# A change to a kernel

A Trainium2 kernel in Tile. Each change is traced through the code before it is run; then its result is given, and at the end why.

## The reference

~~~python
import numpy as np
import jax
import jax.numpy as jnp
def _softmax(x, axis=-1):
    return jax.nn.softmax(x, axis=axis)
def _gelu(x):
    return jax.nn.gelu(x, approximate=True)
def _silu(x):
    return jax.nn.silu(x)
def _sigmoid(x):
    return jax.nn.sigmoid(x)
def _layernorm(x, axis=-1, eps=1e-05):
    m = jnp.mean(x, axis=axis, keepdims=True)
    v = jnp.var(x, axis=axis, keepdims=True)
    return (x - m) / jnp.sqrt(v + eps)
def _scatter_add(tgt, idx, src, axis=0):
    return tgt.at[idx].add(src)
def _segment_sum(src, seg, n):
    return jax.ops.segment_sum(src, seg, n)
kernel_name = 'mk_flamingo_gated_d1_seqx_r2_88a314'
def setup_inputs(seed: int=0):
    np.random.seed(seed)
    _w = jnp.asarray
    def _rec_inputs():
        import jax
        import jax.numpy as jnp
        _rk = jax.random.key(seed)
        x = 7.22e-05 + 1 * jax.random.normal(jax.random.fold_in(_rk, 1), (4, 2048, 512), jnp.float32)
        _lenS = 2048 - jax.random.randint(jax.random.fold_in(_rk, 7), (4,), 0, max(1, 2048 // 4) + 1, jnp.int32)
        _lenS2 = 128 - jax.random.randint(jax.random.fold_in(_rk, 8), (4,), 0, max(1, 128 // 4) + 1, jnp.int32)
        _ctx_1024P = jax.random.normal(jax.random.fold_in(_rk, 11), (4, 16, 512), jnp.float32)
        _ctx_1024c = jax.random.dirichlet(jax.random.fold_in(_rk, 511), 0.3 * jnp.ones((16,), jnp.float32), (4, 128))
        _ctx_1024t = jnp.einsum('bsk,bkd->bsd', _ctx_1024c, _ctx_1024P)
        _ctx_1024t = _ctx_1024t * jax.lax.rsqrt(jnp.mean(jnp.square(_ctx_1024t)) + 1e-12) * 0.953939
        ctx_1024 = -1.52775e-05 + 0.999936 * (_ctx_1024t + 0.3 * jax.random.normal(jax.random.fold_in(_rk, 611), (4, 128, 512), jnp.float32))
        _g = jax.random.normal(jax.random.fold_in(_rk, 9001), (2, 1), jnp.float32)
        _g = jnp.sign(_g) * jnp.maximum(jnp.abs(_g), 1.0) + (_g == 0) * 1.0
        g_xattn = _g[0]
        g_ffn = _g[1]
        return (x, ctx_1024, g_xattn, g_ffn)
    x, ctx_1024, g_xattn, g_ffn = _rec_inputs()
    def _L0_xattn_setup():
        import jax, jax.numpy as jnp
        import numpy as np
        HIDDEN = 512
        key = jax.random.key(seed)
        ks = jax.random.split(key, 8)
        s = 1.0 / np.sqrt(HIDDEN)
        return {'query': jax.random.normal(ks[0], (8, 512, HIDDEN), dtype=jnp.float32), 'ref': jax.random.normal(ks[1], (8, 2048, HIDDEN), dtype=jnp.float32), 'Wq': jax.random.normal(ks[2], (HIDDEN, HIDDEN), dtype=jnp.float32) * s, 'bq': jax.random.normal(ks[3], (HIDDEN,), dtype=jnp.float32) * s, 'Wk': jax.random.normal(ks[4], (HIDDEN, HIDDEN), dtype=jnp.float32) * s, 'bk': jax.random.normal(ks[5], (HIDDEN,), dtype=jnp.float32) * s, 'Wv': jax.random.normal(ks[6], (HIDDEN, HIDDEN), dtype=jnp.float32) * s, 'bv': jax.random.normal(ks[7], (HIDDEN,), dtype=jnp.float32) * s}
    _L0_xattn_all = _L0_xattn_setup()
    _L0_xattn_in = {k: v for k, v in _L0_xattn_all.items() if k in ('Wq', 'bq', 'Wk', 'bk', 'Wv', 'bv')}
    del _L0_xattn_all
    def _L0_ffn_setup():
        import jax, jax.numpy as jnp
        import numpy as np
        D_MODEL = 512
        D_FF = 2048
        NUM_EXPERTS = 8
        B, N = (16, 512)
        key = jax.random.key(seed)
        ks = jax.random.split(key, 7)
        s_in = 1.0 / np.sqrt(D_MODEL)
        s_ff = 1.0 / np.sqrt(D_FF)
        return {'x': jax.random.normal(ks[0], (B, N, D_MODEL), dtype=jnp.float32), 'Wr': jax.random.uniform(ks[1], (D_MODEL, NUM_EXPERTS), jnp.float32, -s_in, s_in), 'br': jax.random.uniform(ks[2], (NUM_EXPERTS,), jnp.float32, -s_in, s_in), 'W1': jax.random.uniform(ks[3], (NUM_EXPERTS, D_MODEL, D_FF), jnp.float32, -s_in, s_in), 'b1': jax.random.uniform(ks[4], (NUM_EXPERTS, D_FF), jnp.float32, -s_in, s_in), 'W2': jax.random.uniform(ks[5], (NUM_EXPERTS, D_FF, D_MODEL), jnp.float32, -s_ff, s_ff), 'b2': jax.random.uniform(ks[6], (NUM_EXPERTS, D_MODEL), jnp.float32, -s_ff, s_ff)}
    _L0_ffn_all = _L0_ffn_setup()
    _L0_ffn_in = {k: v for k, v in _L0_ffn_all.items() if k in ('Wr', 'br', 'W1', 'b1', 'W2', 'b2')}
    del _L0_ffn_all
    return {'x': x, 'ctx_1024': ctx_1024, 'g_xattn': g_xattn, 'g_ffn': g_ffn, 'L0_xattn_Wq': _L0_xattn_in['Wq'], 'L0_xattn_bq': _L0_xattn_in['bq'], 'L0_xattn_Wk': _L0_xattn_in['Wk'], 'L0_xattn_bk': _L0_xattn_in['bk'], 'L0_xattn_Wv': _L0_xattn_in['Wv'], 'L0_xattn_bv': _L0_xattn_in['bv'], 'L0_ffn_Wr': _L0_ffn_in['Wr'], 'L0_ffn_br': _L0_ffn_in['br'], 'L0_ffn_W1': _L0_ffn_in['W1'], 'L0_ffn_b1': _L0_ffn_in['b1'], 'L0_ffn_W2': _L0_ffn_in['W2'], 'L0_ffn_b2': _L0_ffn_in['b2']}
def reference(x, ctx_1024, g_xattn, g_ffn, L0_xattn_Wq, L0_xattn_bq, L0_xattn_Wk, L0_xattn_bk, L0_xattn_Wv, L0_xattn_bv, L0_ffn_Wr, L0_ffn_br, L0_ffn_W1, L0_ffn_b1, L0_ffn_W2, L0_ffn_b2):
    import jax
    import jax.numpy as jnp
    def _L0_xattn_ref(query, ref, Wq, bq, Wk, bk, Wv, bv):
        import jax, jax.numpy as jnp
        import numpy as np
        HIDDEN = 512
        norm_fact = 1.0 / np.sqrt(HIDDEN).astype(np.float32)
        Q = query @ Wq + bq
        K = ref @ Wk + bk
        V = ref @ Wv + bv
        scores = jnp.einsum('bqh,bkh->bqk', Q, K)
        attn = jax.nn.softmax(scores, axis=-1) * norm_fact
        return jnp.einsum('bqk,bkh->bqh', attn, V)
    def _L0_ffn_ref(x, Wr, br, W1, b1, W2, b2):
        import jax, jax.numpy as jnp
        import numpy as np
        D_MODEL = 512
        D_FF = 2048
        NUM_EXPERTS = 8
        B, N = (16, 512)
        scores = jnp.einsum('bh,he->be', x.mean(axis=1), Wr) + br
        top1 = jnp.argmax(scores, axis=-1)
        w1 = W1[top1]
        c1 = b1[top1]
        w2 = W2[top1]
        c2 = b2[top1]
        h = jax.nn.relu(jnp.einsum('bnh,bhf->bnf', x, w1) + c1[:, None, :])
        out = jnp.einsum('bnf,bfh->bnh', h, w2) + c2[:, None, :]
        return out
    x = x + jnp.tanh(g_xattn[0]) * _L0_xattn_ref(_layernorm(x, axis=-1), ctx_1024, L0_xattn_Wq, L0_xattn_bq, L0_xattn_Wk, L0_xattn_bk, L0_xattn_Wv, L0_xattn_bv)
    x = x + jnp.tanh(g_ffn[0]) * _L0_ffn_ref(_layernorm(x, axis=-1), L0_ffn_Wr, L0_ffn_br, L0_ffn_W1, L0_ffn_b1, L0_ffn_W2, L0_ffn_b2)
    return x
_drawn_inputs = setup_inputs
def setup_inputs(seed=0):
    import zlib
    import numpy as np
    out = dict(_drawn_inputs(seed))
    spreads = {}
    factors = {'L0_xattn_bq': 22.725,
     'L0_xattn_bk': 64.0,
     'L0_xattn_bv': 38.444,
     'L0_ffn_b1': 5.918,
     'L0_ffn_b2': 4.733}
    for name, (base, spread) in spreads.items():
        noise = np.random.default_rng([zlib.crc32(name.encode()), seed]).standard_normal(out[name].shape)
        drawn = base * np.exp(spread * noise) if base else spread * noise
        out[name] = jnp.asarray(drawn.astype(out[name].dtype))
    for name, factor in factors.items():
        out[name] = (out[name] * factor).astype(out[name].dtype)
    return out
~~~

## The kernel

This version passes the check below. Parts that the changes do not touch are left out, as marked.

~~~python
from contextlib import ExitStack
import numpy as np
import concourse.bacc as bacc
import concourse.bass as bass
import concourse.tile as tile
from concourse import mybir
from concourse.bass_utils import run_bass_kernel_spmd
from concourse.masks import make_identity
F32 = mybir.dt.float32
I32 = mybir.dt.int32
AF = mybir.ActivationFunctionType
ALU = mybir.AluOpType
AX = mybir.AxisListType
PSUM = bass.MemoryType.PSUM
# ... lines 15 to 26 stand in the diff
        return v.reshape(-1, P).T
    return {
        "x": x,
        "xT": x.reshape(B, NB, P, 4, KC, P).transpose(0, 1, 5, 4, 3, 2),
        "cxT": cx.reshape(B, -1, KC, P).transpose(3, 0, 2, 1),
        "g_x": i["g_xattn"],
        "g_f": i["g_ffn"],
        "WqT": inner(i["L0_xattn_Wq"].T),
        "Wk": inner(i["L0_xattn_Wk"]),
        "Wv": inner(i["L0_xattn_Wv"]),
        "bqk": np.concatenate([columns(i["L0_xattn_bq"]), columns(i["L0_xattn_bk"])], 1),
# ... lines 38 to 46 stand in the diff
    nc = tc.nc
    B, N, H = x.shape
    S = cxT.shape[3]
    E, FF = W1.shape[0], b1.shape[2] * P
# ... lines 51 to 58 stand in the diff
    const = pool("const", 1)
    small = pool("small", 2)
    dram = pool("dram", 1, space=DRAM)
    def rows(t, b, blk):
        return t[b, blk * TB : (blk + 1) * TB, :].rearrange("(p s) h -> p s h", s=4)
    ident = const.tile([P, P], F32, name="ident")
    make_identity(nc, ident)
# ... lines 66 to 68 left out
    gf = const.tile([P, 1], F32, name="gf")
    wr = const.tile([P, KC, E], F32, name="wr")
    brb = const.tile([P, E], F32, name="brb")
    cq = const.tile([P, B * S], F32, name="cq")
    bqk_t = const.tile([P, 2 * KC], F32, name="bqk_t")
    with nc.allow_non_contiguous_dma(reason="small constants"):
        nc.scalar.dma_start(gx, g_x.partition_broadcast(P))
        nc.scalar.dma_start(gf, g_f.partition_broadcast(P))
        nc.scalar.dma_start(bqk_t, bqk)
        nc.scalar.dma_start(brb, br.partition_broadcast(P))
        nc.scalar.dma_start(wr, Wr)
    nc.scalar.activation(gx, gx, AF.Tanh)
    nc.scalar.activation(gf, gf, AF.Tanh)
    nc.vector.tensor_scalar(gx, gx, float(1.0 / np.sqrt(H).astype(np.float32)), None, ALU.mult)
    iota_e = const.tile([P, E], F32, name="iota_e")
# ... lines 84 to 100 stand in the diff
        xt = xp.tile([P, 4, H], F32, tag="x", name=f"x_{b}_{blk}")
        nc.sync.dma_start(xt, rows(x, b, blk))
        yield
        def statistics():
            mv = small.tile([P, 4, 2], F32, tag="mv", name="mv", bufs=4)
            for t in range(4):
                st = small.tile([P, 6], F32, tag="st", name="st", bufs=4)
                nc.vector.bn_stats(st, xt[:, t, :])
                nc.vector.bn_aggr(mv[:, t, :], st)
                if t % 2:
                    yield
            rstd = small.tile([P, 4], F32, tag="rstd", name="rstd", bufs=4)
            ve = small.tile([P, 4], F32, tag="ve", name="ve", bufs=4)
            nc.vector.tensor_scalar(ve, mv[:, :, 1], EPS, None, ALU.add)
            nc.gpsimd.tensor_tensor(rstd, ve, mhalf, ALU.pow)
            return mv, rstd
        _, rstd = yield from statistics()
        psc = ps_a.tile([P, 4, S], F32, tag="pa", name="psc")
        sc = wk.tile([P, 4, S], F32, tag="wk", name="sc")
        for t in range(4):
# ... lines 121 to 129 left out
            if t % 2:
                yield
        nmax = small.tile([P, 4], F32, tag="nmax", name="nmax", bufs=4)
        ssum = small.tile([P, 4], F32, tag="ssum", name="ssum", bufs=4)
        nc.vector.tensor_reduce(nmax, sc, AX.X, ALU.max, negate=True)
        for t in range(4):
            nc.scalar.activation(
                sc[:, t, :], sc[:, t, :], AF.Exp,
                bias=nmax[:, t : t + 1], accum_out=ssum[:, t : t + 1],
            )
        coef = small.tile([P, 4], F32, tag="coef", name="coef", bufs=4)
        nc.vector.reciprocal(coef, ssum)
        nc.vector.tensor_scalar(coef, coef, gx, None, ALU.mult)
        yield
        pp = ps_t.tile([P, TB], F32, tag="pt", name="pp")
        for t in range(4):
            nc.tensor.transpose(pp[:, t * P : (t + 1) * P], sc[:, t, :], ident)
        pT = wk.tile([P, TB], F32, tag="wk", name="pT")
        nc.scalar.copy(pT, pp)
        yield
        for t in range(4):
            pav = ps_a.tile([P, H], F32, tag="pa", name="pav")
            nc.tensor.matmul(pav, lhsT=pT[:, t * P : (t + 1) * P], rhs=Vb, start=True, stop=True)
# ... lines 153 to 164 stand in the diff
                bias=shift[:, t : t + 1], scale=rstd[:, t : t + 1],
            )
            if t % 2:
# ... lines 168 to 174 stand in the diff
                nc.tensor.transpose(
                    pt[:, t * P : (t + 1) * P], z[:, t, kc * P : (kc + 1) * P], ident
                )
            nc.scalar.activation(
                zT[:, kc, :], pt, AF.Copy, accum_out=zsum[b][:, kc, blk : blk + 1]
            )
            if kc % 2:
                yield
        nc.sync.dma_start(z2d[b, blk], zT)
        yield
# ... lines 185 to 192 stand in the diff
        M0 = sp.tile([P, KC, S], F32, name="M0")
        V0 = sp.tile([P, H], F32, name="V0")
        MV[0] = (M0, V0)
        ctxT0 = sp.tile([P, 1, KC, S], F32, name="ctxT0")
        ctxTr = sp.tile([P, B - 1, KC, S], F32, name="ctxTr")
        w = {name: sp.tile([P, KC, H], F32, name=f"w{name}") for name in ("k", "q", "v")}
        nc.sync.dma_start(ctxT0, cxT[:, 0:1])
        nc.sync.dma_start(w["k"], Wk)
        nc.sync.dma_start(w["q"], WqT)
        bvb = sp.tile([P, H], F32, name="bvb")
        with nc.allow_non_contiguous_dma(reason="bias"):
            nc.scalar.dma_start(bvb, bv.partition_broadcast(P))
        bqb = sp.tile([P, KC, P], F32, name="bqb")
        nc.vector.tensor_copy(bqb, bqk_t[:, 0:KC].unsqueeze(2).to_broadcast([P, KC, P]))
        streams = [attention(0, blk, pools) for blk in range(NBLK)]
        next(streams[0])
        nc.sync.dma_start(w["v"], Wv)
        nc.sync.dma_start(ctxTr, cxT[:, 1:B])
        for m in range(KC):
            st = small.tile([P, 6], F32, tag="st", name="st", bufs=4)
            mq = small.tile([P, 2], F32, tag="mq", name="mq", bufs=2)
# ... lines 214 to 218 left out
        def keys(cT, n, KT, M, pc_out):
# ... lines 220 to 238 left out
            pc = ps_k.tile([P, n * S], F32, tag="pk", name="pc")
            for m in range(KC):
                nc.tensor.matmul(
                    pc, lhsT=bqb[:, m, :], rhs=KT[:, m, :], start=m == 0, stop=m == KC - 1
                )
            nc.scalar.copy(pc_out, pc)
        def values(cT, V):
            pv = ps_k.tile([P, H], F32, tag="pk", name="pv")
# ... lines 247 to 250 left out
            nc.vector.tensor_tensor(V, pv, bvb, ALU.add)
        KT0 = sp.tile([P, KC, S], F32, name="KT0")
        keys(ctxT0, 1, KT0, lambda kc: M0[:, kc : kc + 1, :], cq[:, 0:S])
        values(ctxT0[:, 0], V0)
        live = list(streams)
        skew = 4
        step = 0
        while any(live):
            for i, g in enumerate(live):
                if g is not None and step >= skew * i and next(g, StopIteration) is StopIteration:
                    live[i] = None
            step += 1
        KTr = sp.tile([P, KC, (B - 1) * S], F32, name="KTr")
        Ms = sp.tile([P, B - 1, KC, S], F32, name="Ms")
        keys(ctxTr, B - 1, KTr, lambda kc: Ms[:, :, kc, :], cq[:, S : B * S])
        Vs = sp.tile([P, B - 1, H], F32, name="Vs")
        for b in range(1, B):
            values(ctxTr[:, b - 1], Vs[:, b - 1, :])
            nc.scalar.dma_start(Md[b], Ms[:, b - 1, :, :])
# ... lines 270 to 295 stand in the diff
        for kc in range(KC):
            nc.tensor.matmul(
                pr, lhsT=zb[:, kc, :], rhs=wr[:, kc, :], start=kc == 0, stop=kc == KC - 1
            )
        sc = small.tile([P, E], F32, tag="rsc", name="rsc")
        nc.vector.tensor_tensor(sc, pr, brb, ALU.add)
        top = small.tile([P, 1], F32, tag="top", name="top")
        nc.vector.tensor_reduce(top, sc, AX.X, ALU.max)
        key = small.tile([P, E], F32, tag="key", name="key")
        nc.vector.tensor_scalar(key, sc, top, float(E), ALU.is_lt, ALU.mult)
        nc.vector.tensor_tensor(key, key, iota_e, ALU.add)
        e = small.tile([P, 1], F32, tag="e", name="e")
        nc.vector.tensor_reduce(e, key, AX.X, ALU.min)
        ei = small.tile([P, 1], I32, tag="ei", name="ei")
# ... lines 310 to 568 stand in the diff
        nc.sync.dma_start(Mb, Md[b])
        nc.sync.dma_start(Vb, Vd[b])
        MV[b] = (Mb, Vb)
# ... lines 572 to 606 stand in the diff
    for name, a in layouts({k: np.asarray(v) for k, v in inputs.items()}).items():
        a = np.ascontiguousarray(a)
        arrays[f"in_{name}_dram"] = a
        args.append(
            nc.dram_tensor(
                f"in_{name}_dram", a.shape, mybir.dt.from_np(a.dtype), kind="ExternalInput"
# ... lines 613 to 615 left out
    args.append(nc.dram_tensor("out_0_dram", shape, F32, kind="ExternalOutput").ap())
# ... lines 617 to 621 left out
~~~

## The check

Each version is built for the chip and then run in the instruction-level simulator with its race detector on. The run must end, and the outputs must be finite and agree with the reference within bounds. A version can fail by a data race, a semaphore race, a deadlock, NaN or inf, wrong values, a read of memory that it has not written, or a refusal by the build. The simulator fills memory that was never written with NaN and refuses most reads of bytes that still belong to an earlier tile. Tile gives a tile its slot at its first write; tiles of one tag take their slots in the order in which the code first writes them, while other ready work may be reordered; a deadlock over slots is found when the kernel is built. The race detector takes semaphore waits and drains, with what follows from them, as order. Queue order serves between TensorE's matmuls and transposes, except in the row-tile case below; on another engine it does not order a compute instruction's write after an earlier compute instruction's read, whatever the distance. It also counts as data races, when nothing orders them, two engines on one PSUM bank and 32-partition quadrant, reads included; two matmuls from different row tiles of one tiling mode into one bank and quadrant; and two Pool instructions in which different Q7 cores both read or both write the same 16 partitions, the cores being counted from each operand's start partition. A wait on an engine's compute instruction covers its earlier compute instructions. Most reads of SBUF or PSUM bytes last written under another tensor's name are refused, padding included.

## Change 1, to the kernel above

~~~diff
--- before.py
+++ after.py
@@ -15,12 +15,25 @@
 DRAM = bass.MemoryType.DRAM
 P = 128
 EPS = 1e-5
+BLOCKS = ((0, 0), (1, 0), (1, 1), (0, 1))
+RIGHT = {1: 0, 2: 1, 3: 2, 7: 3, 4: 4, 5: 5, 6: 6}
+LEFT = {1: 0, 7: 1, 2: 2, 4: 3, 5: 4, 6: 5, 3: 6}
 def layouts(i):
     x, cx = i["x"], i["ctx_1024"]
     B, N, H = x.shape
     KC, NB = H // P, N // (4 * P)
     W1, W2 = i["L0_ffn_W1"], i["L0_ffn_W2"]
     E, _, FF = W1.shape
+    w1 = W1.reshape(E, 2, 2, P, 2, 2, 2, 2, P)
+    w2 = W2.reshape(E, 2, 2, 2, 2, P, 2, 2 * P)
+    w1 = np.stack(
+        [
+            np.stack([w1[:, j, v, :, :, l, m].transpose(0, 2, 3, 1, 4) for v, m in BLOCKS], 4)
+            for j, l in BLOCKS
+        ],
+        4,
+    )
+    w2 = np.stack([w2[:, :, j, :, :, :, l].transpose(0, 1, 2, 4, 3, 5) for j, l in BLOCKS], 4)
     def inner(w):
         return w.reshape(KC, P, -1).transpose(1, 0, 2)
     def columns(v):
@@ -38,9 +51,9 @@
         "bv": i["L0_xattn_bv"],
         "Wr": inner(i["L0_ffn_Wr"]),
         "br": i["L0_ffn_br"],
-        "W1": W1.reshape(E, 2, 2, P, 2, 4, 2 * P).transpose(0, 5, 1, 4, 3, 2, 6),
+        "W1": w1,
         "b1": i["L0_ffn_b1"].reshape(E, -1, P).transpose(0, 2, 1),
-        "W2": W2.reshape(E, 2, FF // 2 // P, P, 2, H // 2).transpose(0, 1, 4, 3, 2, 5),
+        "W2": w2,
         "b2": i["L0_ffn_b2"],
     }
 def flamingo(tc, ctx, x, xT, cxT, g_x, g_f, WqT, Wk, Wv, bqk, bv, Wr, br, W1, b1, W2, b2, out):
@@ -51,8 +64,8 @@
     KC, FC = H // P, FF // P
     TB = 4 * P
     NBLK = N // TB
-    NG = 4
-    F2, H2, T2_ = FF // 2, H // 2, TB // 2
+    NF = N // (2 * TB)
+    Q = 2 * P
     assert S == P and H == 512 and FF == 2048
     def pool(name, bufs, stack=ctx, **kw):
         return stack.enter_context(tc.tile_pool(name=name, bufs=bufs, **kw))
@@ -84,17 +97,24 @@
     ii = small.tile([P, E], I32, tag="iota", name="ii")
     nc.gpsimd.iota(ii, [[1, E]], base=0, channel_multiplier=0)
     nc.vector.tensor_copy(iota_e, ii)
-    x1d, z2d, Md, Vd = {}, {}, {}, {}
+    x1d, y1d, z2d, Md, Vd = {}, {}, {}, {}, {}
+    W1d, W2d = {}, {}
     for b in range(B):
         Md[b] = dram.tile([P, KC, S], F32, name=f"Md_{b}")
         Vd[b] = dram.tile([P, H], F32, name=f"Vd_{b}")
         for blk in range(NBLK):
             x1d[b, blk] = dram.tile([P, 4, H], F32, name=f"x1d_{b}_{blk}")
+            y1d[b, blk] = dram.tile([P, 4, H], F32, name=f"y1d_{b}_{blk}")
             z2d[b, blk] = dram.tile([P, KC, TB], F32, name=f"z2d_{b}_{blk}")
+        for fh in range(2):
+            for p in range(7):
+                W1d[b, fh, p] = dram.tile([P, 2, 7, P], F32, name=f"W1d_{b}_{fh}_{p}")
+            for p in range(3, 7):
+                W2d[b, fh, p] = dram.tile([P, 4, Q], F32, name=f"W2d_{b}_{fh}_{p}")
     zsum = {}
     MV = {}
     def attention(b, blk, pools):
-        xp, xTp, zp, zTp, wk, ps_t, ps_a = pools
+        xp, xTp, wk, ps_t, ps_a = pools
         Mb, Vb = MV[b]
         xTt = xTp.tile([P, KC, TB], F32, tag="xT", name=f"xT_{b}_{blk}")
         nc.sync.dma_start(xTt, xT[b, blk].rearrange("p c t q -> p c (t q)"))
@@ -153,12 +173,13 @@
             nc.vector.scalar_tensor_tensor(
                 xt[:, t, :], pav, coef[:, t : t + 1], xt[:, t, :], ALU.mult, ALU.add
             )
-            yield
-        nc.sync.dma_start(x1d[b, blk], xt)
+            if t % 2:
+                nc.sync.dma_start(x1d[b, blk][:, t - 1 : t + 1, :], xt[:, t - 1 : t + 1, :])
+            yield
         mv, rstd = yield from statistics()
         shift = small.tile([P, 4], F32, tag="shift", name="shift", bufs=4)
         nc.vector.scalar_tensor_tensor(shift, mv[:, :, 0], -1.0, rstd, ALU.mult, ALU.mult)
-        z = zp.tile([P, 4, H], F32, tag="z", name=f"z_{b}_{blk}")
+        z = xt
         for t in range(4):
             nc.scalar.activation(
                 z[:, t, :], xt[:, t, :], AF.Identity,
@@ -168,7 +189,7 @@
                 yield
         if blk == 0:
             zsum[b] = small.tile([P, KC, NBLK], F32, tag="zsum", name=f"zsum_{b}", bufs=2)
-        zT = zTp.tile([P, KC, TB], F32, tag="zT", name=f"zT_{b}_{blk}")
+        zT = xTp.tile([P, KC, TB], F32, tag="xT", name=f"zT_{b}_{blk}")
         for kc in range(KC):
             pt = ps_t.tile([P, TB], F32, tag="pt", name="pt")
             for t in range(4):
@@ -185,8 +206,7 @@
     with ExitStack() as first:
         sp = pool("setup", 1, first)
         pools = (
-            pool("x0", 4, first), pool("xT0", 3, first), pool("z0", 2, first),
-            pool("zT0", 2, first), pool("wk0", 6, first),
+            pool("x0", 4, first), pool("xT0", 5, first), pool("wk0", 6, first),
             pool("ps_t0", 3, first, space=PSUM), pool("ps_a0", 3, first, space=PSUM),
         )
         ps_k = pool("ps_k", 2, first, space=PSUM)
@@ -270,26 +290,26 @@
             nc.scalar.dma_start(Vd[b], Vs[:, b - 1, :])
     mvp = pool("mvp", 1)
     pools = (
-        pool("xp", 1), pool("xTp", 1), pool("zp", 1), pool("zTp", 1), pool("wk", 2),
-        pool("ps_t", 2, space=PSUM), pool("ps_a", 1, space=PSUM),
+        pool("xp", 1), pool("xTp", 1), pool("wk", 2),
+        pool("ps_t", 1, space=PSUM), pool("ps_a", 1, space=PSUM),
     )
-    ps_a = pools[6]
-    ps_f = pool("ps_f", 5, space=PSUM)
-    w1p = pool("w1p", 13)
-    w2p = pool("w2p", 1)
+    ps_a = pools[4]
+    ps_f = pool("ps_f", 6, space=PSUM)
+    w1p = pool("w1p", 5)
+    w2p = pool("w2p", 2)
+    stp = pool("stp", 1)
     hp = pool("hp", 1)
-    ztp = pool("ztp", 1)
-    sp = pool("sp", 1)
-    xrp = pool("xrp", 1)
-    tmp = pool("tmp", 2)
+    zp = pool("zp", 1)
+    xrp = pool("xrp", 2)
+    rp = pool("rp", 1)
+    cp_ = pool("cp", 4)
+    s7p = pool("s7p", 2)
     expert = {}
-    W2ops = {}
-    W1ops = {}
     def route(b):
         zm = small.tile([P, KC], F32, tag="zm", name="zm")
         nc.vector.tensor_reduce(zm, zsum[b], AX.X, ALU.add)
         nc.vector.tensor_scalar(zm, zm, 1.0 / N, None, ALU.mult)
-        zb = pools[4].tile([P, KC, P], F32, tag="wk", name="zb")
+        zb = pools[2].tile([P, KC, P], F32, tag="wk", name="zb")
         nc.vector.tensor_copy(zb, zm.unsqueeze(2).to_broadcast([P, KC, P]))
         yield
         pr = ps_a.tile([P, E], F32, tag="pa", name="pr")
@@ -310,259 +330,356 @@
         nc.vector.tensor_copy(ei, e)
         ev = nc.sync.value_load(ei[0:1, 0:1], min_val=0, max_val=E - 1)
         b1T = small.tile([P, FC], F32, tag="b1T", name="b1T", bufs=2)
-        b2g = small.tile([P, H], F32, tag="b2g", name="b2g", bufs=2)
-        with nc.allow_non_contiguous_dma(reason="biases"):
+        with nc.allow_non_contiguous_dma(reason="bias"):
+            nc.sync.dma_start(b1T, b1[bass.ds(ev, 1)].rearrange("e p c -> p (e c)"))
+        expert[b] = [ev, b1T, None]
+        yield
+    def bias2(b):
+        b2g = small.tile([P, H], F32, tag="b2g", name="b2g", bufs=1)
+        with nc.allow_non_contiguous_dma(reason="bias"):
+            nc.sync.dma_start(b2g, b2[bass.ds(expert[b][0], 1), :].to_broadcast([P, H]))
+        nc.gpsimd.tensor_tensor(b2g, b2g, gf.to_broadcast([P, H]), ALU.mult)
+        expert[b][2] = b2g
+    def outer_sums(eng, base, tt, ops=(0, 1, 2, 3)):
+        b11, b21, b22, b12 = (base[:, i] for i in range(4))
+        t4, t1, t2 = (tt[:, i] for i in range(3))
+        for i in ops:
+            o, l, r = ((t1, b12, b11), (t2, b22, t1), (t4, b21, t2), (b12, b22, b12))[i]
+            eng.tensor_tensor(o, l, r, ALU.subtract)
+            yield
+    def inner_sums(eng, b, fh, pc, src, lo, n, slot):
+        new = stp.tile([P, 3, 4, P], F32, tag="new", name="new")
+        b11, b21, b22, b12 = (src[:, lo : lo + n, i, :] for i in range(4))
+        t3, t4, t1, t2 = (new[:, 0:n, i, :] for i in range(4))
+        for o, l, r in ((t1, b12, b11), (t2, b22, t1), (t4, b21, t2), (t3, b22, b12)):
+            eng.tensor_tensor(o, l, r, ALU.subtract)
+            yield
+        for i in range(n):
+            d = W1d[b, fh, slot + i]
+            nc.sync.dma_start(d[:, pc, 0:3, :], src[:, lo + i, 0:3, :])
+            nc.sync.dma_start(d[:, pc, 3:7, :], new[:, i])
+    def w1_base(b, fh, pc, t):
+        nc.sync.dma_start(
+            t, W1[bass.ds(expert[b][0], 1), fh, pc].rearrange("e p o i c -> p (e o) i c")
+        )
+    def stage_w1(b, fh, eng):
+        for pc in range(2):
+            base = stp.tile([P, 4, 4, P], F32, tag="base", name="base")
+            tt = stp.tile([P, 3, 4, P], F32, tag="tt", name="tt")
+            w1_base(b, fh, pc, base)
+            yield
+            yield from outer_sums(eng, base, tt)
+            yield from inner_sums(eng, b, fh, pc, base, 0, 3, 0)
+            yield from inner_sums(eng, b, fh, pc, base, 3, 1, 3)
+            yield from inner_sums(eng, b, fh, pc, tt, 0, 3, 4)
+    def stage_w1_first(eng):
+        base = [hp.tile([P, 4, 4, P], F32, tag=f"h{i}", name=f"base{i}") for i in (11, 12)]
+        tt = [hp.tile([P, 3, 4, P], F32, tag=f"h{i}", name=f"tt{i}") for i in (21, 22)]
+        for pc in range(2):
+            w1_base(0, 0, pc, base[pc])
+        for m in (1, 2, 6, 7, 4, 5, 3):
+            i = RIGHT[m]
+            for pc in range(2):
+                if m == 6:
+                    yield from outer_sums(eng, base[pc], tt[pc])
+                src, lo = (base[pc], i) if i < 4 else (tt[pc], i - 4)
+                yield from inner_sums(eng, 0, 0, pc, src, lo, 1, i)
+    def stage_w2(b, fh, eng):
+        for kp in range(2):
+            base = stp.tile([P, 4, 2 * Q], F32, tag="base", name="base2")
+            tt = stp.tile([P, 3, 2 * Q], F32, tag="tt", name="tt2")
             nc.sync.dma_start(
-                b1T, b1[bass.ds(ev, 1)].rearrange("e p c -> p (e c)")
-            )
-            nc.sync.dma_start(b2g, b2[bass.ds(ev, 1), :].to_broadcast([P, H]))
-        nc.vector.tensor_scalar(b2g, b2g, gf, None, ALU.mult)
-        expert[b] = (ev, b1T, b2g)
-        yield
-    todo, late = [], []
-    def w1_load(n, i):
-        if n >= B * NBLK * NG:
+                base, W2[bass.ds(expert[b][0], 1), fh, kp].rearrange("e p o k c -> p (e o) (k c)")
+            )
+            yield
+            yield from outer_sums(eng, base, tt)
+            for p in range(3, 7):
+                src = base[:, 3] if p == 3 else tt[:, p - 4]
+                nc.sync.dma_start(
+                    W2d[b, fh, p][:, 2 * kp : 2 * kp + 2, :].rearrange("p k c -> p (k c)"), src
+                )
+    def stage(b, eng):
+        for fh in range(2):
+            yield from stage_w1(b, fh, eng)
+            yield from stage_w2(b, fh, eng)
+    ORDER = (1, 2, 6, 7, 4, 5, 3)
+    ORDER2 = (1, 7, 6, 2, 4, 5, 3)
+    NS = B * NF * 2
+    W1t, W2t = {}, {}
+    def w1_load(n):
+        s, i = divmod(n, 7)
+        if s >= NS:
             return
-        b, g = n // (NBLK * NG), n % NG
-        if b not in expert:
-            todo.append((n, i))
+        b, fh = s // (2 * NF), s % 2
+        for c in range(2):
+            t = w1p.tile([P, 7, P], F32, tag="w1", name="w1")
+            nc.sync.dma_start(t, W1d[b, fh, RIGHT[ORDER[i]]][:, c])
+            W1t[n, c] = t
+    def w2_load(n):
+        s, i = divmod(n, 14)
+        if s >= NS:
             return
-        ev = expert[b][0]
-        for j in range(2):
-            t = w1p.tile([P, 2, 2 * P], F32, tag="w1", name=f"w1_{i}{j}")
-            nc.sync.dma_start(t, W1[bass.ds(ev, 1), g, i, j].rearrange("e p c f -> p (e c) f"))
-            W1ops.setdefault(n, {})[i, j] = t
-    def flush():
-        again = list(todo)
-        todo.clear()
-        for n, i in again:
-            w1_load(n, i)
-        for n in late:
-            w1_combine(n)
-        late.clear()
-    def combine(eng, new, b11, b12, b21, b22):
-        t1, t2, t4 = new("t1"), new("t2"), new("t4")
-        eng.tensor_tensor(t1, b12, b11, ALU.subtract)
-        eng.tensor_tensor(t2, b22, t1, ALU.subtract)
-        eng.tensor_tensor(b12, b22, b12, ALU.subtract)
-        eng.tensor_tensor(t4, b21, t2, ALU.subtract)
-        return {1: b11, 2: b21, 3: b22, 4: t4, 5: t1, 6: t2, 7: b12}
-    def w1_combine(n):
-        if n >= B * NBLK * NG:
-            return
-        if n not in W1ops:
-            late.append(n)
-            return
-        q = W1ops[n]
-        W1ops[n] = combine(
-            nc.gpsimd, lambda nm: w1p.tile([P, 2, 2 * P], F32, tag="w1", name=f"w1{nm}"),
-            q[0, 0], q[0, 1], q[1, 0], q[1, 1],
-        )
-    def w2_load(b, i, j):
-        ev = expert[b][0]
-        t = w2p.tile([P, FC // 2, H2], F32, tag=f"w2_{i}{j}", name=f"w2_{i}{j}")
-        nc.sync.dma_start(
-            t, W2[bass.ds(ev, 1), i, j].rearrange("e p c h -> p (e c) h")
-        )
-        W2ops.setdefault(b, {})[i, j] = t
-    def w2_combine(b):
-        q = W2ops[b]
-        b11, b12, b21, b22 = q[0, 0], q[0, 1], q[1, 0], q[1, 1]
-        t1, t2, t4 = (
-            w2p.tile([P, FC // 2, H2], F32, tag=f"w2{nm}", name=f"w2{nm}")
-            for nm in ("t1", "t2", "t4")
-        )
-        W2ops[b] = {1: b11, 2: b21, 3: b22, 4: t4, 5: t1, 6: t2, 7: b12}
-        for c in range(0, FC // 2, 2):
-            s = slice(c, c + 2)
-            nc.gpsimd.tensor_tensor(t1[:, s], b12[:, s], b11[:, s], ALU.subtract)
-            nc.gpsimd.tensor_tensor(t2[:, s], b22[:, s], t1[:, s], ALU.subtract)
-            yield
-            nc.gpsimd.tensor_tensor(b12[:, s], b22[:, s], b12[:, s], ALU.subtract)
-            nc.gpsimd.tensor_tensor(t4[:, s], b21[:, s], t2[:, s], ALU.subtract)
-            yield
-    def chain(bank, left, right, cols, ks, fresh):
-        for c in range(cols):
+        b, fh, p = s // (2 * NF), s % 2, RIGHT[ORDER2[i % 7]]
+        t = w2p.tile([P, 4, Q], F32, tag="w2", name="w2")
+        if p < 3:
+            nc.sync.dma_start(
+                t.rearrange("p (a k) c -> p a k c", a=2),
+                W2[bass.ds(expert[b][0], 1), fh, :, :, p].rearrange(
+                    "e a p k c -> p (e a) k c"
+                ),
+            )
+        else:
+            nc.sync.dma_start(t, W2d[b, fh, p])
+        W2t[n] = t
+    def chain(bank, left, right, ks, fresh):
+        for c in range(2):
             for k in range(ks):
                 nc.tensor.matmul(
                     bank[:, c, :], lhsT=left(k, c), rhs=right(k, c),
-                    start=fresh and c == 0 and k == 0, stop=c == cols - 1 and k == ks - 1,
+                    start=fresh and c == 0 and k == 0, stop=c == 1 and k == ks - 1,
                     skip_group_check=True,
                 )
                 yield
-    def run(gen):
-        for _ in gen:
-            pass
     def bank(name):
-        return ps_f.tile([P, 2, 2 * P], F32, tag="pf", name=name)
-    def temp(name, bufs=None):
-        return tmp.tile([P, 2, 2 * P], F32, tag=name, name=name, bufs=bufs)
-    zleft = {}
-    def z_load(b, blk):
-        zt = ztp.tile([P, KC, TB], F32, tag="zt", name=f"zt_{b}_{blk}")
-        nc.sync.dma_start(zt, z2d[b, blk])
-        zleft[b, blk] = zt
-    def z_combine(b, blk):
-        zt = zleft[b, blk]
-        a11, a12 = zt[:, 0:2, 0:T2_], zt[:, 2:4, 0:T2_]
-        a21, a22 = zt[:, 0:2, T2_:TB], zt[:, 2:4, T2_:TB]
-        s1, s2, s4 = (sp.tile([P, 2, T2_], F32, tag=f"s{i}", name=f"s{i}") for i in (1, 2, 4))
-        nc.vector.tensor_tensor(s1, a21, a22, ALU.add)
-        nc.vector.tensor_tensor(s2, s1, a11, ALU.subtract)
-        nc.vector.tensor_tensor(a21, a11, a21, ALU.subtract)
-        nc.vector.tensor_tensor(s4, a12, s2, ALU.subtract)
-        zleft[b, blk] = {1: a11, 2: a12, 3: s4, 4: a22, 5: s1, 6: s2, 7: a21}
-    def ffn(b, blk):
-        ev, b1T, b2g = expert[b]
-        A = zleft.pop((b, blk))
-        xr = xrp.tile([P, 4, H], F32, tag="xr", name=f"xr_{b}_{blk}")
-        nc.sync.dma_start(xr, x1d[b, blk])
-        h = {
-            ij: hp.tile([P, FC // 2, T2_], F32, tag=f"h{ij}", name=f"h{ij}")
-            for ij in ("11", "12", "21", "22")
-        }
-        hS = hp.tile([P, FC // 2, T2_], F32, tag="hS", name="hS")
-        n0 = (b * NBLK + blk) * NG
-        w2 = w2_combine(b) if blk == 0 else iter(())
-        for g in range(NG):
-            n = n0 + g
-            Bt = W1ops.pop(n)
-            pr = [0]
-            def product(bk, m, fresh):
-                run(chain(
-                    bk, lambda k, c: Bt[m][:, k, c * P : (c + 1) * P],
-                    lambda k, c: A[m][:, k, :], 2, 2, fresh,
-                ))
-                if pr[0] == 1:
-                    w1_combine(n + 1)
-                elif pr[0] in (2, 5):
-                    next(w2, None)
-                if pr[0] == 3:
-                    w1_load(n + 2, 0)
-                elif pr[0] == 6:
-                    w1_load(n + 2, 1)
-                pr[0] += 1
-            def relu(dst, src, j):
-                for c in range(2):
-                    f = j * (FC // 2) + 2 * g + c
-                    nc.scalar.activation(
-                        dst[:, 2 * g + c, :], src[:, c, :], AF.Relu, bias=b1T[:, f : f + 1]
+        return ps_f.tile([P, 2, Q], F32, tag="pf", name=name)
+    def inner(product, copied, summed, done):
+        t = {}
+        def m1():
+            t["X"] = bank("X")
+            product(t["X"], 1, True)
+            t["Y"] = bank("Y")
+            nc.scalar.copy(t["Y"], t["X"])
+        def m7():
+            t["Q"] = bank("Q")
+            product(t["Q"], 7, True)
+            t["s7"] = copied(t["Q"])
+        def m6():
+            product(t["Y"], 6, False)
+            nc.scalar.copy(t["Q"], t["Y"])
+        def m2():
+            product(t["X"], 2, False)
+            done(11, t["X"])
+        def m5():
+            product(t["Y"], 5, False)
+            summed(22, t["s7"], t["Y"])
+        def m4():
+            product(t["Q"], 4, False)
+            summed(21, t["s7"], t["Q"])
+        def m3():
+            product(t["Y"], 3, False)
+            done(12, t["Y"])
+        return {1: m1, 2: m2, 3: m3, 4: m4, 5: m5, 6: m6, 7: m7}
+    Zs = {}
+    def z_prepare(b, blk):
+        z = {}
+        for m, i, j in ((1, 0, 0), (2, 0, 1), (7, 1, 0), (4, 1, 1)):
+            z[m] = zp.tile([P, 7, Q], F32, tag=f"z{m}", name=f"z{m}")
+            nc.sync.dma_start(
+                z[m][:, 0:4, :],
+                z2d[b, 2 * blk + i][:, 2 * j : 2 * j + 2, :].rearrange("p c (i q) -> p (c i) q", i=2),
+            )
+        for m in (5, 6, 3):
+            z[m] = zp.tile([P, 7, Q], F32, tag=f"z{m}", name=f"z{m}")
+        Zs[b, blk] = z
+        yield
+        def level2(m):
+            a = [z[m][:, i, :] for i in range(7)]
+            for o, l, r, op in (
+                (4, 1, 3, ALU.add), (5, 4, 0, ALU.subtract),
+                (1, 0, 1, ALU.subtract), (6, 2, 5, ALU.subtract),
+            ):
+                nc.vector.tensor_tensor(a[o], a[l], a[r], op)
+        def level1(o, l, r, op):
+            nc.vector.tensor_tensor(z[o][:, 0:4, :], z[l][:, 0:4, :], z[r][:, 0:4, :], op)
+        level1(5, 7, 4, ALU.add)
+        yield
+        level1(6, 5, 1, ALU.subtract)
+        level2(5)
+        yield
+        level1(7, 1, 7, ALU.subtract)
+        level2(1)
+        yield
+        level1(3, 2, 6, ALU.subtract)
+        level2(2)
+        yield
+        for m in (6, 7, 4, 3):
+            level2(m)
+            yield
+    h = {}
+    def ffn1(b, blk, fh):
+        s = (b * NF + blk) * 2 + fh
+        b1T = expert[b][1]
+        z = Zs[b, blk]
+        for ij in (11, 12, 21, 22):
+            h[ij] = hp.tile([P, 4, TB], F32, tag=f"h{ij}", name=f"h{ij}")
+        r, u = {}, {}
+        def relu(ij, j, src):
+            v, m = divmod(j - 11, 10)
+            f = fh * 8 + (ij % 10 - 1) * 4 + 2 * m
+            for c in range(2):
+                nc.scalar.activation(
+                    h[ij][:, 2 * m + c, v * Q : (v + 1) * Q], src[:, c, :], AF.Relu,
+                    bias=b1T[:, f + c : f + c + 1],
+                )
+        def ctile():
+            return cp_.tile([P, 2, Q], F32, tag="c", name="c")
+        def sums(m, j, v, eng, own=None):
+            if m == 2:
+                c = own or ctile()
+                eng.tensor_tensor(c, r[j], v, ALU.add)
+                relu(11, j, c)
+            elif m == 6:
+                eng.tensor_tensor(r[j], r[j], v, ALU.add)
+            elif m == 7:
+                u[j] = rp.tile([P, 2, Q], F32, tag=f"u{j}", name=f"u{j}")
+                eng.tensor_tensor(u[j], r[j], v, ALU.add)
+            elif m == 4:
+                c = own or ctile()
+                eng.tensor_tensor(c, u[j], v, ALU.add)
+                relu(21, j, c)
+            elif m == 5:
+                eng.tensor_tensor(u[j], u[j], v, ALU.add)
+                eng.tensor_tensor(r[j], r[j], v, ALU.add)
+                relu(22, j, u[j])
+            else:
+                c = own or ctile()
+                eng.tensor_tensor(c, r[j], v, ALU.add)
+                relu(12, j, c)
+        def group(i):
+            m = ORDER[i]
+            n = s * 7 + i
+            wt = [W1t.pop((n, c)) for c in range(2)]
+            def product(bk, q, fresh):
+                for _ in chain(
+                    bk, lambda k, c: wt[c][:, RIGHT[q], :], lambda k, c: z[m][:, LEFT[q], :],
+                    1, fresh,
+                ):
+                    pass
+            def copied(v):
+                t = s7p.tile([P, 2, Q], F32, tag="s7", name="s7")
+                nc.scalar.copy(t, v)
+                return t
+            def first(j):
+                r[j] = rp.tile([P, 2, Q], F32, tag=f"r{j}", name=f"r{j}")
+                return r[j]
+            def summed(j, a, v):
+                c = first(j) if m == 1 else ctile()
+                nc.vector.tensor_tensor(c, a, v, ALU.add)
+                if m != 1:
+                    sums(m, j, c, nc.gpsimd, c)
+            def done(j, v):
+                if m == 1:
+                    nc.scalar.copy(first(j), v)
+                else:
+                    sums(m, j, v, nc.vector)
+            return inner(product, copied, summed, done)
+        last = None
+        for i in range(8):
+            cur = group(i) if i < 7 else None
+            for k, (who, m) in enumerate((
+                (cur, 1), (last, 5), (cur, 7), (last, 4), (cur, 6), (last, 3), (cur, 2)
+            )):
+                if who:
+                    who[m]()
+                    yield
+                if k == 5:
+                    if i == 6:
+                        for c in range(4):
+                            nc.vector.tensor_tensor(
+                                h[21][:, c, :], h[11][:, c, :], h[21][:, c, :], ALU.subtract
+                            )
+                    if i + 2 < 7:
+                        w1_load(s * 7 + i + 2)
+            last = cur
+    def ffn2(b, blk, fh):
+        s = (b * NF + blk) * 2 + fh
+        b2g = expert[b][2]
+        hS = hp.tile([P, 4, TB], F32, tag="hS", name="hS")
+        A = {1: h[11], 2: h[12], 7: h[21], 5: hS, 4: h[22], 6: hS, 3: h[12]}
+        xr = {}
+        def tokens(t, i, cp):
+            return t[b, 2 * blk + i][:, 2 * cp : 2 * cp + 2, :]
+        def load(cp):
+            for i in range(2):
+                xr[cp, i] = xrp.tile([P, 2, H], F32, tag=f"xr{i}", name="xr", bufs=1)
+                nc.sync.dma_start(xr[cp, i], tokens(y1d if fh else x1d, i, cp))
+                if not fh:
+                    nc.gpsimd.tensor_tensor(
+                        xr[cp, i], xr[cp, i], b2g.unsqueeze(1).to_broadcast([P, 2, H]), ALU.add
                     )
-            X, Y, Z, V = bank("X"), bank("Y"), bank("Z"), bank("V")
-            product(X, 1, True)
-            r1 = temp("r1")
-            nc.scalar.copy(r1, X)
-            yield
-            product(Y, 6, True)
-            u2 = temp("u2")
-            nc.vector.tensor_tensor(u2, r1, Y, ALU.add)
-            yield
-            product(Z, 7, True)
-            u3 = temp("u3", 1)
-            nc.vector.tensor_tensor(u3, u2, Z, ALU.add)
-            yield
-            product(V, 5, True)
-            c22 = temp("c")
-            nc.vector.tensor_tensor(c22, u3, V, ALU.add)
-            relu(h["22"], c22, 1)
-            yield
-            product(X, 2, False)
-            relu(h["11"], X, 0)
-            yield
-            product(Z, 4, False)
-            c21 = temp("c")
-            nc.vector.tensor_tensor(c21, u2, Z, ALU.add)
-            relu(h["21"], c21, 0)
-            yield
-            product(V, 3, False)
-            c12 = temp("c")
-            nc.vector.tensor_tensor(c12, u2, V, ALU.add)
-            relu(h["12"], c12, 1)
-            sl = slice(2 * g, 2 * g + 2)
-            nc.vector.tensor_tensor(hS[:, sl, :], h["21"][:, sl, :], h["22"][:, sl, :], ALU.add)
-            nc.vector.tensor_tensor(
-                h["21"][:, sl, :], h["11"][:, sl, :], h["21"][:, sl, :], ALU.subtract
-            )
-            yield
-        nc.gpsimd.tensor_tensor(xr, xr, b2g.unsqueeze(1).to_broadcast([P, 4, H]), ALU.add)
-        run(w2)
-        Bt = W2ops[b]
-        A = {1: h["11"], 2: h["12"], 7: h["21"], 5: hS, 4: h["22"], 6: hS, 3: h["12"]}
-        last = blk == NBLK - 1
-        def product(bk, m, fresh):
-            i = 0
-            for _ in chain(
-                bk, lambda k, c: A[m][:, k, c * P : (c + 1) * P],
-                lambda k, c: Bt[m][:, k, :], 2, FC // 2, fresh,
-            ):
-                i += 1
-                if i % 4 == 0 and i < FC:
-                    yield
-        def part(i, j):
-            return xr[:, 2 * i : 2 * i + 2, j * H2 : (j + 1) * H2]
-        def result(eng, i, j, v):
-            eng.scalar_tensor_tensor(part(i, j), v, gf, part(i, j), ALU.mult, ALU.add)
-        def store(i):
-            nc.sync.dma_start(rows(out, b, blk)[:, 2 * i : 2 * i + 2, :], xr[:, 2 * i : 2 * i + 2, :])
-        X, Z = bank("X2"), bank("Z2")
-        yield from product(X, 1, True)
-        r1 = temp("r1")
-        nc.scalar.copy(r1, X)
-        if last and b + 1 < B:
-            w2_load(b + 1, 0, 0)
-        yield
-        yield from product(X, 2, False)
-        result(nc.vector, 0, 0, X)
-        if last and b + 1 < B:
-            w2_load(b + 1, 1, 0)
-        yield
-        if not last:
-            z_load(b, blk + 1)
-        elif b + 1 < B:
-            z_load(b + 1, 0)
-        yield from product(Z, 7, True)
-        a = temp("u3", 1)
-        nc.vector.tensor_tensor(a, r1, Z, ALU.add)
-        if last and b + 1 < B:
-            w2_load(b + 1, 0, 1)
-        yield
-        V = bank("V2")
-        yield from product(V, 5, True)
-        q = temp("c")
-        nc.vector.tensor_tensor(q, a, V, ALU.add)
-        hf = FC // 4
-        for s in (slice(0, hf), slice(hf, 2 * hf)):
-            nc.vector.tensor_tensor(hS[:, s, :], hS[:, s, :], h["11"][:, s, :], ALU.subtract)
-            nc.vector.tensor_tensor(
-                h["12"][:, s, :], h["12"][:, s, :], hS[:, s, :], ALU.subtract
-            )
-        yield
-        yield from product(Z, 4, False)
-        if not last:
-            z_combine(b, blk + 1)
-        elif b + 1 < B:
-            z_combine(b + 1, 0)
-        yield
-        Y = bank("Y2")
-        yield from product(Y, 6, True)
-        u2 = temp("u2")
-        nc.vector.tensor_tensor(u2, r1, Y, ALU.add)
-        d = temp("c")
-        nc.vector.tensor_tensor(d, u2, Z, ALU.add)
-        result(nc.vector, 1, 0, d)
-        d = temp("c")
-        nc.vector.tensor_tensor(d, q, Y, ALU.add)
-        result(nc.vector, 1, 1, d)
-        store(1)
-        yield
-        yield from product(V, 3, False)
-        d = temp("c")
-        nc.vector.tensor_tensor(d, u2, V, ALU.add)
-        result(nc.vector, 0, 1, d)
-        store(0)
-        if last and b + 1 < B:
-            w2_load(b + 1, 1, 1)
-        yield
+        def store(cp, i):
+            if fh:
+                nc.sync.dma_start(
+                    rows(out, b, 2 * blk + i)[:, 2 * cp : 2 * cp + 2, :], xr[cp, i]
+                )
+            else:
+                nc.sync.dma_start(tokens(y1d, i, cp), xr[cp, i])
+        def s2(cp):
+            cs = slice(cp * Q, (cp + 1) * Q)
+            for k in (slice(0, 2), slice(2, 4)):
+                nc.vector.tensor_tensor(
+                    hS[:, k, cs], h[22][:, k, cs], h[21][:, k, cs], ALU.subtract
+                )
+        def s41(cp):
+            cs = slice(cp * Q, (cp + 1) * Q)
+            for k in (slice(0, 2), slice(2, 4)):
+                nc.vector.tensor_tensor(hS[:, k, cs], hS[:, k, cs], h[11][:, k, cs], ALU.add)
+        def group(cp):
+            def product(bk, q, fresh):
+                n = s * 14 + cp * 7 + ORDER2.index(q)
+                wt = W2t.pop(n)
+                w2_load(n + 2)
+                for _ in chain(
+                    bk, lambda k, c: A[q][:, k, cp * Q + c * P : cp * Q + (c + 1) * P],
+                    lambda k, c: wt[:, k, :], 4, fresh,
+                ):
+                    pass
+            def add(j, v):
+                i, m = divmod(j - 11, 10)
+                o = xr[cp, i][:, :, m * Q : (m + 1) * Q]
+                nc.vector.scalar_tensor_tensor(o, v, gf, o, ALU.mult, ALU.add)
+            def copied(v):
+                t = s7p.tile([P, 2, Q], F32, tag="s7", name="s7")
+                nc.scalar.copy(t, v)
+                add(21, t)
+                add(22, t)
+                return t
+            return inner(product, copied, lambda j, a, v: add(j, v), add)
+        cur = group(0)
+        load(0)
+        s2(0)
+        for cp in range(2):
+            cs = slice(cp * Q, (cp + 1) * Q)
+            nxt = group(1) if cp == 0 else None
+            if cp == 0:
+                cur[1]()
+                yield
+            cur[7]()
+            yield
+            cur[6]()
+            yield
+            cur[2]()
+            for k in (slice(0, 2), slice(2, 4)):
+                nc.vector.tensor_tensor(
+                    h[12][:, k, cs], h[12][:, k, cs], hS[:, k, cs], ALU.subtract
+                )
+                nc.vector.tensor_tensor(hS[:, k, cs], hS[:, k, cs], h[11][:, k, cs], ALU.add)
+            yield
+            cur[4]()
+            if cp == 0:
+                s2(1)
+            yield
+            cur[5]()
+            store(cp, 1)
+            yield
+            cur[3]()
+            store(cp, 0)
+            yield
+            if nxt:
+                load(1)
+                nxt[1]()
+                yield
+            cur = nxt
     def ahead(b):
         Mb = mvp.tile([P, KC, S], F32, tag="M", name=f"M_{b}")
         Vb = mvp.tile([P, H], F32, tag="V", name=f"V_{b}")
@@ -572,35 +689,75 @@
         for blk in range(NBLK):
             yield from attention(b, blk, pools)
         yield from route(b)
-        flush()
-    for _ in route(0):
-        pass
+    for _ in range(6):
+        bk = bank("begin")
+        nc.tensor.matmul(
+            bk.rearrange("p a q -> p (a q)"), lhsT=ident, rhs=cq, start=True, stop=True
+        )
+    def run(gen):
+        for _ in gen:
+            pass
+    run(route(0))
+    bias2(0)
+    run(stage_w1_first(nc.vector))
     for n in range(2):
-        w1_load(n, 0)
-        w1_load(n, 1)
-    z_load(0, 0)
-    z_combine(0, 0)
-    w1_combine(0)
-    for i in range(2):
-        for j in range(2):
-            w2_load(0, i, j)
+        w1_load(n)
+    run(z_prepare(0, 0))
+    run(stage_w2(0, 0, nc.gpsimd))
+    def second_half():
+        yield from stage_w1(0, 1, nc.gpsimd)
+        yield from stage_w2(0, 1, nc.gpsimd)
+    staged = second_half()
     for b in range(B):
+        if b:
+            bias2(b)
         slow = ahead(b + 1) if b + 1 < B else None
         if b == 0:
             for _ in range(6):
                 next(slow)
-        for blk in range(NBLK):
-            for step, _ in enumerate(ffn(b, blk)):
-                if slow is None:
-                    continue
-                if step < 28:
-                    go = step % 3 != 2 if blk == NBLK - 1 else step % 5 in (0, 2)
-                else:
-                    go = step % 4 != 3
-                if go:
-                    next(slow, None)
-                if blk == NBLK - 1 and step == 27:
-                    run(slow)
+        clock = [0.0, 0.0, 0.0]
+        def tick(dt, b=b, clock=clock):
+            nonlocal slow, staged
+            clock[0] += dt
+            if staged is not None:
+                while clock[1] < clock[0]:
+                    clock[1] += 1.4
+                    if next(staged, StopIteration) is StopIteration:
+                        staged = None
+                        break
+            if slow is not None:
+                while clock[2] < clock[0]:
+                    clock[2] += 3.3
+                    if next(slow, StopIteration) is StopIteration:
+                        slow = None
+                        staged = stage(b + 1, nc.gpsimd)
+                        clock[1] = clock[0]
+                        break
+        for blk in range(NF):
+            for fh in range(2):
+                s = (b * NF + blk) * 2 + fh
+                prep = iter(())
+                for i, _ in enumerate(ffn1(b, blk, fh)):
+                    if i == 44:
+                        for n in range(2):
+                            w2_load(s * 14 + n)
+                    tick(0.87)
+                if fh:
+                    if blk + 1 < NF:
+                        prep = z_prepare(b, blk + 1)
+                    elif b + 1 < B:
+                        prep = z_prepare(b + 1, 0)
+                for i, _ in enumerate(ffn2(b, blk, fh)):
+                    next(prep, None)
+                    tick(3.46)
+                run(prep)
+                if blk == NF - 1 and fh == 1:
+                    for g in (slow, staged):
+                        if g is not None:
+                            run(g)
+                    slow = staged = None
+                for n in range(2):
+                    w1_load((s + 1) * 7 + n)
 def kernel(**inputs):
     nc = bacc.Bacc("TRN2", target_bir_lowering=False, num_devices=1)
     arrays, args = {}, []
~~~

### Trace

1. The diff in order.
   - `BLOCKS`, `RIGHT`, `LEFT`: new block orders.
   - `layouts`: W1 becomes [E,2,2,P,4,4,P] and W2 becomes [E,2,2,P,4,2,256].
   - DRAM tiles `y1d`, `W1d`, `W2d` are added.
   - `attention`: `z = xt`, zT shares tag "xT", and x1d is stored in halves.
   - Pools: PSUM is 1+1+6; `stp`, `zp`, `rp`, `cp_`, `s7p` are new; `w1p` has 5 bufs and `w2p` 2.
   - Staging generators, loaders, `inner`, `z_prepare`, `ffn1`, `ffn2`, six "begin" matmuls and clocked driving are new.

2. Space, second phase, bytes per partition.
   - mvp 4096, xp 8192, xTp 8192, wk 4096: 24576.
   - w1 5*3584=17920, w2 8192, stp 6144+8192+6144=20480, hp 5*8192=40960, zp 7*7168=50176, xr 8192, rp 8*2048=16384, cp 8192, s7 4096. Running total 199168.
   - const and small hold cq 2048, ident 512, b2g 2048 and small pieces, about 6.5 KB. The sum is near 205700 of about 212,800, so it fits by about 7 KB.
   - PSUM is 8 banks in both phases (3+3+2, then 1+1+6).

3. W1 layout. H = j,v,P and FF = fh,l,m,c,P. `w1[:, j, v, :, :, l, m]` leaves E,P,fh,c,P; the transpose gives E,fh,c,P,P; the two stacks at axis 4 put outer before inner. `"e p o i c -> p (e o) i c"` gives [P,4,4,P], equal to `base`. The bias index `fh * 8 + (ij % 10 - 1) * 4 + 2 * m` plus c matches FF = fh*1024+l*512+m*256+c*128.

4. W2 layout. Removing j and l leaves E,fh,kp,k,P,256; the transpose moves P before k, and the stack puts o after P. The h chunk 2m+c equals 2kp+k. The raw load of blocks 0..2 gives p,a,k,c, matching the tile view.

5. Algebra. Right operands are t1=b12-b11, t2=b22-t1, t4=b21-t2, t3=b22-b12. `RIGHT` maps 7 to slot 3 and 4,5,6 to tt 0,1,2; `new` holds t3,t4,t1,t2 in slots 3..6. The z tile after load is a11,a21,a12,a22, matching `LEFT`. `level2` forms s1 in 4, s2 in 5, s3 in 1, s4 in 6. `level1` forms z6 before `level2(5)`, z7 before `level2(1)`... the code issues `level1(7, 1, 7)` first, and z3 precedes `level2(2)`. Every outer sum reads unmodified blocks.

6. `inner`: X=P1 and Y is its copy; Q=P7 and s7 is its copy; Y+=P6, Q=Y; X+=P2 gives c11; Y+=P5, plus s7, gives c22; Q+=P4, plus s7, gives c21; Y+=P3 gives c12. The outer `sums` over 1,2,6,7,4,5,3 follow the same identities with r and u.

7. Are Y and Q seeds added to or overwritten? ScalarE writes leave the written bits alone, and a matmul without the start flag adds only where the bit is set. In `chain` c=0 starts and clears the bank, then c=0 and c=1 set both 256-column halves, so every used bank ends fully set. The first seeds depend on the "begin" matmuls: each writes 512 columns of cq with start. Earlier transposes could leave a bank partly set, so all six slots must be visited. Six tiles of one tag with six bufs cover them if slots rotate; the Trainium skill does not say which free slot is taken. This is the main residue. cq is fully written by the two `keys` calls.

8. PSUM occupancy in `ffn1`: cur X,Y,Q with last Y,Q is 5 of 6. With rotation, group i+2 returns to group i's banks after its m3. `ffn2` starts `nxt` only after m3. Two s7 buffers cover cur and last.

9. w1 slots: tiles 0..3 are preloaded; at i=0 the load of group 2 takes slot five, and its second tile waits for group 0, whose remaining matmuls need no later load. Middle trip i=3 is the same; at i=5 `i + 2 < 7` stops. No slot cycle appears. w2: `w2_load(n + 2)` waits for wt of n, which the matmuls release.

10. Duplicate loads: at the end of `ffn2`, n+2 reaches the next s, and `i == 44` loads those two again. The orphans are written, never read, and released, so the second pair takes their slots. The orphan read of slot 3 does touch W2d of the next stage, so it must be written already.

11. Clock. `ffn1` yields 4+6*7+3=49, times 0.87 is 42.6; `ffn2` yields 14, times 3.46 is 48.4. At s=0, `second_half` has 34+10=44 steps, ending near 62, before the first early W2d read near 85 and the W1d read at 91. For b+1: attention has 18 visible yields, 72 in four blocks, plus a few; 76*3.3=251 of 364. Then W1 and W2 of fh=0 take 44*1.4=62, reaching 313, before the early read near 357. `slow` ends inside `tick`, so `stage(b + 1)` is created and the rest is run out. A few hidden yields would not break this.

12. z lifetime: `z_prepare` runs in `ffn2` of fh=1, where z is not read; 9 yields fit in 14 calls. z2d of b+1 exists since `slow` ended.

13. `ffn2` operands. h21 becomes h11-h21 after h21 is complete. hS=h22-h21 is s2; after `cur[2]` h12 becomes h12-hS, then hS+h11 is s1, in time for 5 and 3. `s2(1)` writes other columns. gf times b2g is added only for fh=0; y1d is reread in the same slices.

14. Legality: GpSimd reads only SBUF. VectorE takes one PSUM input each time. PSUM-to-PSUM copies on ScalarE are fp32.

15. Attention: the x1d half stores read xt before the in-place activation, and Tile tracks that write after read. zT under "xT" with one buf comes after the scores release xTt. In setup, the sixth tile finds xT of stream 0 free.

16. Weighing. No certain fault was found. The riskiest access is the matmul without start onto the ScalarE-seeded Y; it closes on `start=True` over 512 columns in the "begin" loop and on both halves in `chain`. If slots did not rotate, wrong values would come first. The forecast is a pass.

Verdict before the run: it passes the check (chance of passing: 77 in 100).

### Result

The version passed the check.

## Why change 1 passed

A near version produced NaN or inf:

~~~text
NonfiniteError: W1d_0_1_0_113 has 114688 nan elements, 100%
~~~

From that version to this one:

~~~diff
--- before.py
+++ after.py
@@ -589,5 +589,6 @@
                                 h[21][:, c, :], h[11][:, c, :], h[21][:, c, :], ALU.subtract
                             )
-                    w1_load(s * 7 + i + 2)
+                    if i + 2 < 7:
+                        w1_load(s * 7 + i + 2)
             last = cur
     def ffn2(b, blk, fh):
@@ -672,6 +673,4 @@
             store(cp, 1)
             yield
-            if cp == 0:
-                pass
             cur[3]()
             store(cp, 0)
@@ -706,5 +705,4 @@
     run(z_prepare(0, 0))
     run(stage_w2(0, 0, nc.gpsimd))
-    rest = iter(())
     def second_half():
         yield from stage_w1(0, 1, nc.gpsimd)
@@ -751,6 +749,4 @@
                         prep = z_prepare(b + 1, 0)
                 for i, _ in enumerate(ffn2(b, blk, fh)):
-                    if i == 8 and fh:
-                        pass
                     next(prep, None)
                     tick(3.46)
@@ -760,5 +756,7 @@
                         if g is not None:
                             run(g)
-                    slow = None
+                    slow = staged = None
+                for n in range(2):
+                    w1_load((s + 1) * 7 + n)
 def kernel(**inputs):
     nc = bacc.Bacc("TRN2", target_bir_lowering=False, num_devices=1)
~~~

The rule comes from the code: a staged DRAM block must be written earlier in the code than the load that reads it. After the first stage, the blocks of `W1d` and `W2d` are filled by a generator paced by `tick`, so a load issued too early reads nothing written.

In the near version `w1_load(s * 7 + i + 2)` had no guard. In `ffn1` with s=0, i=5 asks for n=7, stage 1, block `W1d[0, 1, 0]`. That point follows 4+28+6=38 yields, or 33.06 on the clock, after 24 calls of `staged`. Each `pc` pass has 17 yields, and the store of slot 0 for `pc=1` comes only on call 27. So `[:, 0]` was written and `[:, 1]` was not. That half has 128·7·128=114688 elements, the message's count with 100% NaN.

Now `if i + 2 < 7` stops those loads, and the two `w1_load((s + 1) * 7 + n)` calls run after `ffn2`. For s=0 that is 91.07 on the clock, while `second_half` ends after 44 steps, at 61.6. At a batch's last stage both generators are run out before the loads.

The early `w2_load(n + 2)` remains: its first `W2d` read comes at 87.6, also after staging.

On a chip. No chip run of this version is shown, and a pass in the simulator leaves that open.

The trace in hindsight. The forecast was right. Step 11 decided it, by setting the staging clock against the early W2d read and the W1d read at 91; step 9 quoted `i + 2 < 7` but used it only for slots, and step 16 ranked the PSUM seed as the riskiest access instead.
Two of the figures in step 11 are false: "near 85" is 42.63+13·3.46=87.6, and "near 357" is 364.3−3.46=360.8. Neither margin turns.
Step 7's slot rotation and step 11's "few hidden yields" were guesses; the pass shows the values came out right in the simulator only.

To carry over. When a prefetch reads DRAM blocks that a paced generator writes, count the generator's calls made before the earliest prefetch, including those that cross into the next stage, and compare with the call that stores each half.
